# A change to a kernel

A Trainium2 kernel in raw Bass. Each change is traced through the code before it is run; then its result is given, and at the end why.

## The inputs

The reference program's inputs, by name, type and shape:

~~~text
x: float32 [1250, 768]
src: int32 [20000]
dst: int32 [20000]
edge_type_34: int32 [20000]
L0_gnn_W1: float32 [768, 768]
L0_gnn_b1: float32 [768]
L0_gnn_W2: float32 [768, 768]
L0_gnn_b2: float32 [768]
L1_gnn_W_rel: float32 [34, 768, 768]
L1_gnn_W_root: float32 [768, 768]
L1_gnn_b_rgcn: float32 [768]
L1_gnn_W_gcn: float32 [768, 768]
L1_gnn_b_gcn: float32 [768]
L2_gnn_W1: float32 [768, 768]
L2_gnn_att_src1: float32 [768]
L2_gnn_att_dst1: float32 [768]
L2_gnn_b1: float32 [768]
L2_gnn_W2: float32 [768, 768]
L2_gnn_att_src2: float32 [768]
L2_gnn_att_dst2: float32 [768]
L2_gnn_b2: float32 [768]
L3_gnn_W: float32 [768, 768]
L3_gnn_b: float32 [768]
~~~

## The kernel

This version passes the check below. Parts that the changes do not touch are left out, as marked.

~~~python
from contextlib import ExitStack
import concourse.bass as bass
from concourse import mybir
P = 128
F32 = mybir.dt.float32
F32R = mybir.dt.float32r
I32 = mybir.dt.int32
U16 = mybir.dt.uint16
BF16 = mybir.dt.bfloat16
ALU = mybir.AluOpType
ACT = mybir.ActivationFunctionType
AX = mybir.AxisListType
ds = bass.ds
FAR = 1.0e30
EPS = 1.0e-5
SLOPE = 0.2
QUAD = 4
class EdgeSems:
    def __init__(self, sem):
        self.pads = sem("pre_pads")
        self.const = sem("pre_const")
        self.zeros = sem("pre_zeros")
        self.rows = sem("pre_rows")
        self.rows2 = sem("pre_rows2")
        self.floats = sem("pre_floats")
        self.turned = sem("pre_turned")
# ... lines 27 to 36 left out
        self.recs = sem("pre_recs")
        self.rec_ready = sem("pre_rec_ready")
        self.rec_copy = sem("pre_rec_copy")
        self.chain = sem("pre_chain")
class AdjSems:
    def __init__(self, sem):
# ... lines 43 to 46 left out
        self.turned = sem("adj_turned")
        self.copied = sem("adj_copied")
        self.inv = sem("adj_inv")
        self.root = sem("adj_root")
        self.dinv = sem("adj_dinv")
# ... lines 52 to 58 stand in the diff
        self.act = sem("ln0_act")
        self.chain = sem("ln0_chain")
class RelSems:
    def __init__(self, sem):
        self.addr = sem("rel_addr")
# ... lines 64 to 69 stand in the diff
        self.mm = sem("rel_mm")
        self.ybuf = sem("rel_ybuf")
        self.yout = sem("rel_yout")
        self.stored = sem("rel_stored")
class SumSems:
    def __init__(self, sem):
        self.bias = sem("sum_bias")
        self.copied = sem("sum_copied")
        self.turned = sem("sum_turned")
# ... lines 79 to 82 left out
        self.ylow = sem("sum_ylow")
        self.ymm = sem("sum_ymm")
        self.ofree = sem("sum_ofree")
# ... lines 86 to 90 left out
        self.turned = sem(f"{name}_turned")
# ... lines 92 to 97 left out
        self.chain = sem(f"{name}_chain")
# ... lines 99 to 101 left out
        self.copied, self.turned, self.high, self.low, self.mm, self.ohigh, self.ofree = sems
        self.first, self.last = first, first + tiles
class Aggregation:
    def __init__(self, sem, name, sems, first, tiles, residual, normed, attention):
        self.high, self.low, self.mm, self.ofree = sems
        self.first, self.last = first, first + tiles
        self.bias = sem(f"{name}_bias")
# ... lines 109 to 118 left out
def gnn_stack(nc, A, out):
    x, src, dst, rel = A["x"], A["src"], A["dst"], A["edge_type_34"]
    N, D = x.shape
    E = src.shape[0]
    NR = A["L1_gnn_W_rel"].shape[0]
    KB = D // P
    KG = KB // 2
    HF = D // 2
    NT = -(-N // P)
    NP = NT * P
    EC = -(-E // P)
    ECP = -(-(EC + QUAD - 1) // QUAD) * QUAD
    EFULL = E // P
    ELAST = E - EFULL * P
    CH = NR + (E - 1) // P
    CH += CH % 2
    RC = CH + 1
    YROWS = ECP * P + P
    LASTROWS = N - (NT - 1) * P
    assert D % (2 * P) == 0 and NT % 2 == 0 and NR % 2 == 0 and KB == 6 and ELAST > 0
    x_state = nc.dram_tensor("x_state", (NP, D), F32).ap()
    h_table = nc.dram_tensor("h_table", (NP, D), F32).ap()
    records = nc.dram_tensor("records", (P * RC, 2), I32).ap()
    messages = nc.dram_tensor("messages", (YROWS, D), F32).ap()
    inv_table = nc.dram_tensor("inv_table", (NP * NR, 1), F32).ap()
    with ExitStack() as ctx:
        def sb(name, shape, dt):
            return ctx.enter_context(nc.sbuf_tensor(name, shape, dt))
        def sem(name):
            return ctx.enter_context(nc.semaphore(name))
        adj = sb("adj", [P, NT, NP], U16)
        h_act = sb("h_act", [P, NT, D], F32)
        xw = sb("xw", [P, 2, NT, D], F32R)
        w_a = sb("w_a", [P, 2, KB, D], F32R)
# ... lines 153 to 160 stand in the diff
        ident_bf = sb("ident_bf", [P, P], BF16)
        ones_r = sb("ones_r", [P, 2], F32R)
        consts = sb("consts", [P, 3], F32)
# ... lines 164 to 176 stand in the diff
        ctl_col = sb("ctl_col", [1, NT], I32)
        deg = sb("deg", [P, NT], F32)
        dinv = sb("dinv", [P, NT], F32)
        att = sb("att", [P, 2, NT], F32)
        att_two = sb("att_two", [P, 2, 1], F32)
        seg_max = sb("seg_max", [P, 2, NT], F32)
        stats = sb("stats", [P, 2, 6], F32)
        mv = sb("mv", [P, 5], F32)
        att_s, att_d = att[:, 0, :], att[:, 1, :]
        w_edge = w_index[:].bitcast(F32)
# ... lines 187 to 192 left out
        y_part = xw[:, :, 0:QUAD, :]
# ... lines 194 to 199 left out
        eq_tile = h_flat[:, 0:NT * ECP].rearrange("p (t j) -> p t j", t=NT)
        eq_work = h_flat[:, NT * ECP:2 * NT * ECP].rearrange("p (t j) -> p t j", t=NT)
        ohw = P + NP + NR
        oh = h_flat[:, n_eq:n_eq + ohw].bitcast(BF16).rearrange("p (u n) -> p u n", u=2)
        adj_t = rows_flat[:, 0:NP]
        logit = [rows_flat[:, g * (NP // 2):(g + 1) * (NP // 2)].rearrange("p (s d) -> p s d", d=P) for g in range(2)]
# ... lines 206 to 213 stand in the diff
        agg_flat = agg_w[:].rearrange("p a s d -> p (a s d)")
        zero_rows = agg_flat.bitcast(F32)[:, 0:3 * D].rearrange("p (r d) -> p r d", d=D)
        stage_a = rows_flat[:, 0:3 * P].bitcast(I32).rearrange("p (a n) -> p a n", a=3)
        stage_b = rows_flat[0:32, 3 * P:6 * P].bitcast(I32).rearrange("p (a n) -> p a n", a=3)
# ... lines 218 to 225 left out
        before = h_flat[:, work0 + 3 * ECP:work0 + 3 * ECP + P]
        ps = ctx.enter_context(nc.psum_tensor("ps", [P, 8, 512], F32))
# ... lines 228 to 233 left out
        def acc_out(u):
            return ps[:, 2 + 2 * u:4 + 2 * u, 0:HF]
        def halves(ap):
            return ap.rearrange("p (h n) -> p h n", h=2)
        LIST = ["L0a", "L0b"] + ["rel"] * NR + ["root", "L1", "L2a", "L2b", "L3"]
        w_no = {n: LIST.index(n) for n in ("L0a", "L0b", "rel", "root", "L1", "L2a", "L2b", "L3")}
        w_land = [sem(f"w_land{h}") for h in range(2)]
# ... lines 241 to 251 stand in the diff
        t_sems = [sem(f"t_{n}") for n in ("copied", "turned", "high", "low", "mm", "ohigh", "ofree")]
        g_sems = [sem(f"g_{n}") for n in ("high", "low", "mm", "ofree")]
        RESID = ("L0b", "L1", "L2b", "L3")
        T = {n: Transform(t_sems, i * NT, NT) for i, n in enumerate(STAGES)}
        G = {n: Aggregation(sem, "g" + n, g_sems, i * NT, NT, n in RESID, n != "L3", n in ("L2a", "L2b"))
             for i, n in enumerate(STAGES)}
        S = {n: ScoreSems(sem, "s" + n) for n in ("L2a", "L2b")}
# ... lines 259 to 265 stand in the diff
        DENSE = {"L0a": "L0_gnn_W1", "L0b": "L0_gnn_W2", "root": "L1_gnn_W_root", "L1": "L1_gnn_W_gcn",
                 "L2a": "L2_gnn_W1", "L2b": "L2_gnn_W2", "L3": "L3_gnn_W"}
        QMAX = NT * (ECP // QUAD)
        BH = NT // 2
        def tile_pairs(eng, body):
            with eng.Fori(0, NT // 2 - 1) as i:
                for u in range(2):
                    body(2 * i + u, u, True, True)
            body(NT - 2, 0, True, False)
            body(NT - 1, 1, False, False)
# ... lines 276 to 278 left out
        def quads(eng, t):
            q0, q1 = bounds(eng, ctl_quad, t, QMAX)
            return q0, q1, eng.value_load(ctl_col[0:1, ds(t, 1)], min_val=0, max_val=EC - 1)
        def column(c0, q, q0, k, last=ECP - 1):
            return nc.s_assert_within(c0 + q * QUAD + k - q0 * QUAD, 0, last,
                                      skip_runtime_bounds_check_because="a tile's quads end within the padded columns")
        def tile_rows(ap, t):
            return ap[:, ds(t, 1), :].rearrange("p a d -> p (a d)")
# ... lines 287 to 289 left out
        def _(sp):
            for a, v in enumerate((src, dst, rel)):
                sp.dma_start(stage_a[:, a, :], v[0:P * P].rearrange("(j i) -> j i", i=P)).then_inc(pre.rows, 16)
            sp.wait_ge(pre.pads, 1)
            for a, v in enumerate((src, dst, rel)):
                sp.dma_start(stage_b[0:EFULL - P, a, :], v[P * P:EFULL * P].rearrange("(j i) -> j i", i=P))\
                  .then_inc(pre.rows2, 16)
                sp.dma_start(stage_b[EFULL - P:EFULL - P + 1, a, 0:ELAST], v[EFULL * P:E].rearrange("(j i) -> j i", j=1))\
# ... lines 298 to 312 stand in the diff
            def dense_weights(n, w):
                for h in range(2):
                    sp.wait_ge(w_low, 2 * n - 1 + h)
# ... lines 316 to 322 stand in the diff
                    sp.wait_ge(g.xout, 16 * t)
                    if n != "L3":
                        sp.wait_ge(g.norm, t)
                    sp.dma_start(xtile, x_state[ds(t * P, P), :]).then_inc(g.xin, 16)
                    sp.wait_ge(g.xadd, t + 1)
                    if n != "L3":
                        sp.dma_start(x_state[ds(t * P, P), :], xtile).then_inc(g.xout, 16)
                    elif more:
                        sp.dma_start(out[ds(t * P, P), :], xtile).then_inc(g.xout, 16)
                    else:
                        sp.dma_start(out[t * P:N, :], xtile[0:LASTROWS, :]).then_inc(g.xout, 16)
                    if n == "L0b":
                        sp.wait_ge(g.table, 16 * t)
                        sp.wait_ge(g.act, t + 1)
                        sp.dma_start(h_table[ds(t * P, P), :], tile_rows(h_act, t)).then_inc(g.table, 16)
                tile_pairs(sp, one)
                sp.wait_ge(g.xout, 16 * NT)
                if n == "L0b":
                    sp.wait_ge(g.table, 16 * NT)
            sp.wait_ge(pre.eq_done, 1)
            for h in range(2):
                half_weights(h, A[DENSE["L0a"]])
# ... lines 345 to 357 stand in the diff
            bias_row(BIAS["L0b"], G["L0b"].bias, G["L0a"].ofree, G["L0a"].last + 2)
            w_rel = A["L1_gnn_W_rel"]
            dense_weights(w_no["rel"], w_rel[0])
            residual_tiles("L0b")
            with sp.Fori(1, NR) as r:
                for h in range(2):
                    sp.wait_ge(w_low, r * 2 + (w_no["rel"] * 2 - 1 + h))
                    sp.dma_start(w_raw[:, 3 * h:3 * h + 3, :],
# ... lines 366 to 381 stand in the diff
                half_weights(h, A[DENSE["L1"]])
            bias_row(BIAS["L1"], G["L1"].bias, Q.ofree, NT + 2)
            dense_weights(w_no["L2a"], A[DENSE["L2a"]])
            residual_tiles("L1")
            for n, last, nxt in (("L2a", "L1", "L2b"), ("L2b", "L2a", "L3")):
                sp.wait_ge(G[last].ofree, G[last].last + 2)
                if n == "L2a":
                    sp.wait_ge(G[last].norm, NT)
                for k, part in enumerate(("src", "dst")):
                    a = A[f"L2_gnn_att_{part}{1 if n == 'L2a' else 2}"]
                    sp.dma_start(att_rows[k], a.rearrange("(a d) -> a d", a=1).broadcast_to([P, D])).then_inc(S[n].att_row, 16)
# ... lines 393 to 401 left out
        def _(pool):
# ... lines 403 to 414 left out
            pool.iota(node_of[:], pattern=[[P, NT]], base=0, channel_multiplier=1,
                      allow_small_or_imprecise_dtypes=True).then_inc(pre.const, 1)
            pool.iota(col_no, pattern=[[1, ECP]], base=0, channel_multiplier=0,
                      allow_small_or_imprecise_dtypes=True).then_inc(pre.const, 1)
            pool.iota(col_up, pattern=[[1, ECP]], base=1, channel_multiplier=0,
                      allow_small_or_imprecise_dtypes=True).then_inc(pre.const, 1)
            pool.iota(col_down, pattern=[[-1, ECP]], base=ECP, channel_multiplier=0,
                      allow_small_or_imprecise_dtypes=True).then_inc(pre.const, 1)
            pool.memset(w_index[:], 0).then_inc(pre.const, 1)
            pool.wait_ge(pre.const, 13)
            pool.affine_select(out=ident[:], in_=ident[:], compare_op=ALU.not_equal, fill=1.0, base=0,
                               pattern=[[-1, P]], channel_multiplier=1).then_inc(pre.const, 1)
# ... lines 427 to 433 stand in the diff
            pool.wait_ge(pre.recs, 16)
# ... lines 435 to 445 stand in the diff
                for k in range(4):
                    put(4 * i + k, k, i)
            for j in range((EC - 1) // 4 * 4, EC):
# ... lines 449 to 493 stand in the diff
            def split_high(n, slot, after, count):
                act.wait_ge(after, count)
                for h in range(2):
                    act.wait_ge(w_land[h], n * 16 + 16)
                    act.activation(w_slot[slot][:, 0, 3 * h:3 * h + 3, :], w_raw[:, 3 * h:3 * h + 3, :], ACT.Copy)\
                       .then_inc(w_high, 1)
            def turn_high(s, t, busy):
                for g in range(KG):
                    act.wait_ge(s.turned, KG * t + (g + 1))
                    if busy:
                        act.wait_ge(s.mm, KG * t + (g + 1 - KG))
                    act.activation(h_t[:, 0, 2 * g:2 * g + 2, :], turn_group(g).rearrange("p (k n) -> p k n", k=2), ACT.Copy)\
                       .then_inc(s.high, 1)
            def transform(n):
                s = T[n]
                turn_high(s, s.first, False)
                def one(t, u, more, _):
# ... lines 511 to 513 left out
                    act.activation(halves(tile_rows(xw[:, 0], t)), acc_out(u), ACT.Copy,
                                   scale=dinv[:, ds(t, 1)] if n not in S else 1.0).then_inc(s.ohigh, 1)
# ... lines 516 to 537 left out
            def agg_gat(n):
                g, s = G[n], S[n]
                act.wait_ge(T[n].ofree, T[n].last + 2)
                for k in range(2 * NT):
                    if k >= 2:
                        act.wait_ge(s.best, k - 1)
                    act.activation(pen[:, k % 2, :], adj[:, k // 2, (k % 2) * (NP // 2):(k % 2 + 1) * (NP // 2)], ACT.Relu,
                                   bias=consts[:, 1:2], scale=-FAR).then_inc(s.pen, 1)
                def weights(t, busy):
                    act.wait_ge(s.row, t + 1)
                    for k in range(2):
                        if busy:
                            act.wait_ge(g.low, 2 * t + (2 * g.first + k - 1))
                        for b in range(BH):
                            ins = act.activation(logit[k][:, b, :], score_row(t, 0), ACT.Identity,
                                                 bias=att_s[:, BH * k + b:BH * k + b + 1])
# ... lines 554 to 589 left out
            act.sem_inc(R.yout, 2)
            act.wait_ge(G["L0b"].mm, 2 * G["L0b"].last)
            turn_high(R, 0, False)
            with act.Fori(0, NR // 2) as i:
                for u in range(2):
                    r = 2 * i + u
                    c0, c1 = bounds(act, ctl_rel, r, CH)
                    split_high(r + (w_no["rel"] + 1), 1 - u, R.mm, c0 * KG)
                    with act.Fori(c0, c1) as c:
# ... lines 599 to 605 stand in the diff
                    act.wait_ge(Q.turned, KG * t + (g + 1))
                    act.wait_ge(Q.mm, KG * t)
                    act.activation(h_t[:, 0, 2 * g:2 * g + 2, :], turn_group(g).rearrange("p (k n) -> p k n", k=2), ACT.Copy)\
                       .then_inc(Q.high, 1)
# ... lines 610 to 619 stand in the diff
            split_high(w_no["L2a"], 0, T["L1"].mm, KG * T["L1"].last)
            agg_gcn("L1")
            transform("L2a")
            split_high(w_no["L2b"], 0, T["L2a"].mm, KG * T["L2a"].last)
# ... lines 624 to 630 left out
        def _(dve):
# ... lines 632 to 647 left out
            def transform(n):
# ... lines 649 to 653 left out
                if n in S:
                    dve.wait_ge(S[n].att_row, 32)
                def one(t, u, more, _):
                    if more:
                        dve.wait_ge(s.turned, KG * t + KG * s.first)
                        copy(t + 1, 1 - u)
                        turn_low(s, t + (s.first + 1))
                    dve.wait_ge(s.ohigh, t + (s.first + 1))
                    ins = dve.scalar_tensor_tensor(
                        halves(tile_rows(xw[:, 1], t)), acc_out(u), 1.0 if n in S else dinv[:, ds(t, 1)],
# ... lines 664 to 670 stand in the diff
                    ins.then_inc(s.ofree, 1)
                    if n in S:
                        dve.wait_ge(s.ofree, t + (s.first + 3))
                        dve.tensor_copy(att[:, :, ds(t, 1)], att_two[:]).then_inc(S[n].kept, 1)
# ... lines 675 to 685 stand in the diff
                dve.wait_ge(s.chain, wait_chain + 2)
                dve.wait_ge(s.stat, t + 1)
                dve.tensor_scalar(tile_rows(h_act, t), xtile, mv[:, 0:1], mv[:, 3:4], ALU.subtract, ALU.mult)\
                   .then_inc(s.norm, 1)
            def finish(n, t, u):
                g = G[n]
                dve.wait_ge(g.mm, 2 * t + 2 * (g.first + 1))
                scale = dinv[:, ds(t, 1)]
                if n in S:
# ... lines 695 to 701 stand in the diff
                    dve.wait_ge(g.ofree, t + (g.first + 3))
                    dve.sem_inc(g.norm, 1)
                    return
                dve.wait_ge(g.ofree, t + (g.first + 3))
                dve.wait_ge(g.xin, t * 16 + 16)
# ... lines 707 to 713 stand in the diff
                    for k in range(2):
                        dve.wait_ge(g.high, 2 * t + (2 * g.first + k + 1))
                        b = slice(BH * k, BH * (k + 1))
# ... lines 717 to 719 left out
                if n == STAGES[0]:
                    dve.sem_inc(g.ofree, 2)
                dve.wait_ge(g.bias, 16)
# ... lines 723 to 865 left out
            with dve.Fori(0, NT) as t:
# ... lines 867 to 869 left out
                q0, q1, c0 = quads(dve, t)
                with dve.Fori(q0, q1) as q:
                    for k in range(QUAD):
                        j = column(c0, q, q0, k)
                        o = oh[:, k % 2]
                        dve.wait_ge(C.mm, q * QUAD + (k + 1))
                        dve.tensor_scalar(o[:, 0:P], iota_n[:, ds(t * P, P)], edge[:, 1, ds(j, 1)], None, ALU.is_equal)
                        dve.tensor_scalar(o[:, P:P + NP], iota_n[:], edge[:, 0, ds(j, 1)], None, ALU.is_equal)
                        dve.tensor_scalar(o[:, P + NP:ohw], iota_n[:, 0:NR], edge[:, 2, ds(j, 1)], None, ALU.is_equal)\
                           .then_inc(C.hot, 1)
                dve.wait_ge(C.evac, t + 1)
# ... lines 881 to 894 stand in the diff
            split_low(w_no["L0b"], 0)
            agg_gcn("L0a")
            dve.wait_ge(G["L0a"].act, NT)
# ... lines 898 to 904 stand in the diff
                    c0, c1 = bounds(dve, ctl_rel, r, CH)
# ... lines 906 to 911 stand in the diff
            dve.sem_inc(Q.ylow, QUAD)
            with dve.Fori(0, NT) as t:
                dve.wait_ge(Q.turned, KG * t)
                dve.tensor_copy(rows[:, 0, :], tile_rows(h_act, t)).then_inc(Q.copied, 1)
                turn_low(Q, t)
                q0, q1, c0 = quads(dve, t)
                with dve.Fori(q0, q1) as q:
                    for k in range(QUAD):
                        j = column(c0, q, q0, k)
# ... lines 921 to 930 stand in the diff
            transform("L1")
            split_low(w_no["L2a"], 0)
            agg_gcn("L1")
            dve.wait_ge(G["L1"].act, NT)
# ... lines 935 to 937 left out
            dve.wait_ge(G["L2a"].act, NT)
# ... lines 939 to 941 left out
            dve.wait_ge(G["L2b"].act, NT)
# ... lines 943 to 945 left out
        def _(pe):
            def turn(s, tile):
                for g in range(KG):
                    for k in (2 * g, 2 * g + 1):
                        ins = pe.transpose(turn_out(k), tile[:, k * P:(k + 1) * P], ident[:])
                    ins.then_inc(s.turned, 1)
            def products(s, t, g, w, acc, stop):
                pe.wait_ge(s.low, KG * t + (g + 1))
                for k in (2 * g, 2 * g + 1):
                    for a, b in ((0, 0), (0, 1), (1, 0)):
                        for h in range(2):
                            ins = pe.matmul(acc(h), h_t[:, a, k, :], w[:, b, k, h * HF:(h + 1) * HF],
# ... lines 958 to 975 left out
            def aggregate(n):
                g = G[n]
                gat = n in S
                def rows_of_scores(t):
                    pe.wait_ge(S[n].diag, t + 1)
                    for which in range(2):
                        ins = pe.matmul(score_row(t, which), ones[:], diag[:, which * P:(which + 1) * P], start=True, stop=True)
                    ins.then_inc(S[n].row, 1)
                if gat:
                    s = S[n]
                    pe.wait_ge(s.best, 2 * NT)
                    for t in range(NT):
                        ins = pe.transpose(ps_flat[:, t * P:(t + 1) * P], low_best[:, t * P:(t + 1) * P], ident[:])
                    ins.then_inc(s.turned, 1)
                    rows_of_scores(0)
                def one(t, u, more, _):
                    if gat and more:
                        rows_of_scores(t + 1)
                    for k in range(2):
# ... lines 995 to 997 left out
                        for b in range(BH * k, BH * (k + 1)):
                            for a, c in ((0, 0), (0, 1), (1, 0)):
                                first, last = b == 0 and a == 0 and c == 0, b == NT - 1 and a == 1
                                for h in range(2):
                                    ins = pe.matmul(ps[:, 2 + 2 * u + h, 0:HF], agg_w[:, a, b, :],
                                                    xw[:, c, b, h * HF:(h + 1) * HF], start=first, stop=last,
                                                    skip_group_check=True)
                                if gat and c == 0:
                                    ins = pe.matmul(ps[:, 2 + 2 * u, HF:HF + 2], agg_w[:, a, b, :], ones_r[:],
# ... lines 1007 to 1011 left out
            for a in range(3):
                pe.transpose(ps[:, 0, a * P:(a + 1) * P], float_a[:, a, :], ident[:])
                ins = pe.transpose(ps[:, 1, a * 32:(a + 1) * 32], float_b[:, a, :], ident[0:32, 0:32])
# ... lines 1015 to 1023 left out
            pe.matmul(ps[:, 4, 64:64 + NR], ones[:], own, start=True, stop=True, skip_group_check=True).then_inc(pre.prefix, 1)
            cuts = [(0, 512), (512, 1024), (1024, NP + NR)]
            pe.wait_ge(pre.rec_ready, 1)
            pe.sem_inc(C.mm, 2)
            with pe.Fori(0, NT) as t:
                pe.wait_ge(C.self_hot, t + 1)
                pe.wait_ge(C.evac, t)
# ... lines 1031 to 1037 stand in the diff
                        pe.wait_ge(C.hot, q * QUAD + (k + 1))
                        for lo, hi in cuts:
                            ins = pe.matmul(ps_flat[:, lo:hi], oh[:, k % 2, 0:P], oh[:, k % 2, P + lo:P + hi],
                                            start=False, stop=True, skip_group_check=True)
                        ins.then_inc(C.mm, 1)
                pe.wait_ge(C.evac, t + 1)
                pe.wait_ge(C.copied, t)
                for b in range(NT):
                    ins = pe.transpose(ps_flat[:, 3 * 512 + b * P:3 * 512 + (b + 1) * P], adj_t[:, b * P:(b + 1) * P], ident[:])
                ins.then_inc(C.turned, 1)
            pe.wait_ge(C.copied, NT)
            transform("L0a")
            aggregate("L0a")
            transform("L0b")
# ... lines 1052 to 1069 stand in the diff
                        products(R, c, 2, w_slot[u], rel_acc(c), True)
            chunks = pe.value_load(ctl_rel[0:1, NR:NR + 1], min_val=1, max_val=CH)
            pe.wait_ge(R.low, chunks * KG + KG)
            pe.wait_ge(R.yout, chunks + 2)
            pe.wait_ge(w_low, 2 * (w_no["root"] + 1))
            pe.sem_inc(Q.ymm, QUAD)
            with pe.Fori(0, NT) as t:
                pe.wait_ge(Q.copied, t + 1)
                pe.wait_ge(Q.low, KG * t)
                turn(Q, rows[:, 0, :])
# ... lines 1080 to 1086 stand in the diff
                        pe.wait_ge(Q.ylow, q * QUAD + (k + 1 + QUAD))
                        for b in range(2):
                            for h in range(2):
                                ins = pe.matmul(rel_acc(t)(h), agg_w[:, 0, k, :], y_part[:, b, k, h * HF:(h + 1) * HF],
                                                start=False, stop=True, skip_group_check=True)
                        ins.then_inc(Q.ymm, 1)
# ... lines 1093 to 1115 left out
~~~

## The check

Each version is built for the chip and then run in the instruction-level simulator with its race detector on. The run must end, and the outputs must be finite and agree with the reference within bounds. A version can fail by a data race, a semaphore race, a deadlock, NaN or inf, wrong values, a read of memory that it has not written, or a refusal by the build. The simulator fills memory that was never written with NaN and refuses most reads of bytes that still belong to an earlier tile.

## Change 1, to the kernel above

~~~diff
--- before.py
+++ after.py
@@ -52,7 +52,6 @@
         self.chain = sem("adj_chain")
 class NormSems:
     def __init__(self, sem):
-        self.land = sem("ln0_land")
         self.stat = sem("ln0_stat")
         self.root = sem("ln0_root")
         self.norm = sem("ln0_norm")
@@ -64,6 +63,7 @@
         self.got = sem("rel_got")
         self.wgot = sem("rel_wgot")
         self.wkept = sem("rel_wkept")
+        self.copied = sem("rel_copied")
         self.turned = sem("rel_turned")
         self.high = sem("rel_high")
         self.low = sem("rel_low")
@@ -153,8 +153,8 @@
         w_raw = sb("w_raw", [P, KB, D], F32)
         agg_w = sb("agg_w", [P, 2, NT, P], F32R)
         h_t = sb("h_t", [P, 2, KB, P], F32R)
-        rows = sb("rows", [P, 3, D], F32)
-        bias = sb("bias", [P, D], F32)
+        rows = sb("rows", [P, 4, D], F32)
+        bias = rows[:, 3, :]
         iota_n = sb("iota_n", [P, NP], U16)
         ident = sb("ident", [P, P], F32)
         ones = sb("ones", [P, P], F32)
@@ -164,13 +164,12 @@
         node_of = sb("node_of", [P, NT], F32)
         edge = sb("edge", [P, 3, ECP], F32)
         rec_out = sb("rec_out", [P, ECP, 3], I32)
-        rec_in = sb("rec_in", [P, RC, 2], I32)
+        rec_in = sb("rec_in", [P, RC + 2, 2], I32)
         rec_stage = sb("rec_stage", [P, 4, 3], I32)
-        gather_at = sb("gather_at", [P, 1], I32)
-        scatter_at = sb("scatter_at", [P, 2], I32)
-        w_index = sb("w_index", [P, RC + 1], I32)
-        w_at = sb("w_at", [P, 1], I32)
-        w_got = sb("w_got", [P, 1], F32)
+        at_flat = rec_stage[:].rearrange("p a w -> p (a w)")
+        gather_at, w_at, scatter_at = at_flat[:, 0:1], at_flat[:, 1:2], at_flat[:, 2:4]
+        w_got = at_flat[:, 4:5].bitcast(F32)
+        w_index = sb("w_index", [P, RC + 2], I32)
         ctl_rel = sb("ctl_rel", [1, NR + 2], I32)
         ctl_half = sb("ctl_half", [1, 2], I32)
         ctl_quad = sb("ctl_quad", [1, NT + 1], I32)
@@ -206,8 +205,7 @@
         low_best = rows_flat[:, 0:NP]
         pen = rows_flat[:, NP:NP + NP // 2].bitcast(BF16).rearrange("p (u n) -> p u n", u=2)
         xtile = rows[:, 2, :]
-        att_rows = [xtile, bias[:]]
-        y_raw = [w_raw[:, 2 * b:2 * b + 2, :] for b in range(2)]
+        att_rows = [xtile, bias]
         agg_f = agg_w[:].bitcast(F32)
         self_hot = rows_flat[:, NP:NP + (NP + NR) // 2].bitcast(BF16)
         diag = rows_flat[:, NP:NP + 2 * P]
@@ -241,11 +239,12 @@
         w_high = sem("w_high")
         w_low = sem("w_low")
         pre = EdgeSems(sem)
-        x_copy, x_zero, y_zero = sem("x_copy"), sem("x_zero"), sem("y_zero")
+        x_land = [sem(f"x_land{u}") for u in range(2)]
+        x_copy, zeroed = sem("x_copy"), sem("zeroed")
         rec_slot = [sem(f"rec_slot{k}") for k in range(4)]
         rec_back = sem("rec_back")
         inv_store = sem("inv_store")
-        pool_turn, dve_turn, pe_turn = sem("pool_turn"), sem("dve_turn"), sem("pe_turn")
+        turn_taken = sem("turn_taken")
         C = AdjSems(sem)
         LN = NormSems(sem)
         STAGES = ("L0a", "L0b", "L1", "L2a", "L2b", "L3")
@@ -259,7 +258,7 @@
         R = RelSems(sem)
         y_store = [sem(f"y_store{u}") for u in range(2)]
         Q = SumSems(sem)
-        y_land = [sem(f"y_land{b}") for b in range(2)]
+        y_land = [sem(f"y_land{b}") for b in range(QUAD)]
         block = ctx.enter_context(nc.Block())
         BIAS = {"L0a": "L0_gnn_b1", "L0b": "L0_gnn_b2", "L1": "L1_gnn_b_gcn", "L2a": "L2_gnn_b1", "L2b": "L2_gnn_b2",
                 "L3": "L3_gnn_b"}
@@ -298,15 +297,15 @@
                   .then_inc(pre.rows2, 16)
             sp.dma_start(x_state[0:N, :], x).then_inc(x_copy, 16)
             sp.wait_ge(pre.zeros, 1)
-            sp.dma_start(x_state[N:NP, :], zero_rows[0:NP - N, 0, :]).then_inc(x_zero, 16)
+            sp.dma_start(x_state[N:NP, :], zero_rows[0:NP - N, 0, :]).then_inc(zeroed, 16)
             at = E
             while at < ECP * P:
                 n = min(ECP * P - at, 3 * 80)
                 sp.dma_start(messages[at:at + n, :].rearrange("(p r) d -> p r d", r=3), zero_rows[0:n // 3, :, :])\
-                  .then_inc(y_zero, 16)
+                  .then_inc(zeroed, 16)
                 at += n
             sp.wait_ge(pre.filled, 1)
-            sp.dma_start(records.rearrange("(p c) w -> p c w", p=P), rec_in[:]).then_inc(pre.recs, 16)
+            sp.dma_start(records.rearrange("(p c) w -> p c w", p=P), rec_in[:, 0:RC, :]).then_inc(pre.recs, 16)
             def half_weights(h, w):
                 sp.dma_start(w_raw[:, 3 * h:3 * h + 3, :], w[3 * h * P:3 * (h + 1) * P, :].rearrange("(k p) d -> p k d", p=P))\
                   .then_inc(w_land[h], 16)
@@ -316,7 +315,7 @@
                     half_weights(h, w)
             def bias_row(name, signal, after, count):
                 sp.wait_ge(after, count)
-                sp.dma_start(bias[:], A[name].rearrange("(a d) -> a d", a=1).broadcast_to([P, D])).then_inc(signal, 16)
+                sp.dma_start(bias, A[name].rearrange("(a d) -> a d", a=1).broadcast_to([P, D])).then_inc(signal, 16)
             def residual_tiles(n):
                 g = G[n]
                 def one(t, u, more, _):
@@ -345,13 +344,14 @@
             sp.wait_ge(C.inv, NT)
             sp.dma_start(inv_table.rearrange("(t p r) a -> p t (r a)", p=P, r=NR), inv_cnt).then_inc(inv_store, 16)
             sp.wait_ge(x_copy, 16)
-            sp.wait_ge(x_zero, 16)
-            sp.wait_ge(y_zero, 16 * 2)
+            sp.wait_ge(zeroed, 16 * 3)
             sp.wait_ge(C.turned, NT)
-            def first_norm(t, u, more, _):
-                sp.wait_ge(LN.norm, t)
-                sp.dma_start(xtile, x_state[ds(t * P, P), :]).then_inc(LN.land, 16)
-            tile_pairs(sp, first_norm)
+            for u in range(2):
+                sp.dma_start(rows[:, 1 + u, :], x_state[u * P:(u + 1) * P, :]).then_inc(x_land[u], 16)
+            with sp.Fori(1, NT // 2) as i:
+                for u in range(2):
+                    sp.wait_ge(LN.norm, 2 * i + (u - 1))
+                    sp.dma_start(rows[:, 1 + u, :], x_state[ds(i * (2 * P) + u * P, P), :]).then_inc(x_land[u], 16)
             sp.wait_ge(inv_store, 16)
             bias_row(BIAS["L0a"], G["L0a"].bias, C.dinv, 1)
             dense_weights(w_no["L0b"], A[DENSE["L0b"]])
@@ -366,16 +366,15 @@
                                  w_rel[ds(r, 1), 3 * h * P:3 * (h + 1) * P, :].rearrange("a (k p) d -> p (a k) d", p=P))\
                       .then_inc(w_land[h], 16)
             dense_weights(w_no["root"], A[DENSE["root"]])
-            bias_row("L1_gnn_b_rgcn", Q.bias, G["L0b"].ofree, G["L0b"].last + 2)
             sp.wait_ge(w_low, 2 * (w_no["root"] + 1))
-            sp.wait_ge(R.stored, 1)
+            bias_row("L1_gnn_b_rgcn", Q.bias, R.stored, 1)
             with sp.Fori(0, NT) as t:
                 q0, q1, c0 = quads(sp, t)
                 with sp.Fori(q0, q1) as q:
-                    for b in range(2):
-                        j = column(c0, q, q0, 2 * b, ECP - 2)
-                        sp.wait_ge(Q.ylow, q * QUAD + 2 * b + 2)
-                        sp.dma_start(y_raw[b], messages[ds(j * P, 2 * P), :].rearrange("(a p) d -> p a d", p=P))\
+                    for b in range(QUAD):
+                        j = column(c0, q, q0, b)
+                        sp.wait_ge(Q.ylow, q * QUAD + b + 1)
+                        sp.dma_start(w_raw[:, b, :], messages[ds(j * P, P), :])\
                           .then_inc(y_land[b], 16)
             sp.wait_ge(Q.ofree, NT + 2)
             for h in range(2):
@@ -427,7 +426,7 @@
             pool.affine_select(out=before[:], in_=before[:], compare_op=ALU.is_gt, fill=0.0, base=0,
                                pattern=[[1, P]], channel_multiplier=-1).then_inc(pre.const, 1)
             pool.memset(rec_in[:, :, 0:1], 0).then_inc(pre.const, 1)
-            pool.iota(rec_in[:, :, 1:2], pattern=[[0, RC], [1, 1]], base=ECP * P, channel_multiplier=1).then_inc(pre.const, 1)
+            pool.iota(rec_in[:, :, 1:2], pattern=[[0, RC + 2], [1, 1]], base=ECP * P, channel_multiplier=1).then_inc(pre.const, 1)
             pool.iota(rec_out[:, :, 2:3], pattern=[[P, ECP], [1, 1]], base=0, channel_multiplier=1).then_inc(pre.const, 1)
             pool.wait_ge(pre.const, 18)
             pool.sem_inc(pre.filled, 1)
@@ -435,11 +434,11 @@
             pool.wait_ge(pre.rec_ready, 1)
             def put(j, k, turn):
                 pool.wait_ge(rec_slot[k], 16 * turn)
-                pool.sem_inc(pool_turn, 1)
+                pool.sem_inc(turn_taken, 1)
                 pool.tensor_copy(rec_stage[:, k, :], rec_out[:, ds(j, 1), :].rearrange("p a w -> p (a w)"))\
                     .then_inc(pre.rec_copy, 1)
                 pool.wait_ge(pre.rec_copy, j + 1)
-                pool.sem_inc(pool_turn, 1)
+                pool.sem_inc(turn_taken, 1)
                 pool.indirect_dma_start(out=records, out_offset=bass.IndirectOffsetOnAxis(rec_stage[:, k, 0:1], 0),
                                         in_=rec_stage[:, k, 1:3], in_offset=None).then_inc(rec_slot[k], 16)
             with pool.Fori(0, (EC - 1) // 4) as i:
@@ -449,45 +448,49 @@
                 put(j, j % 4, j // 4)
             for k in range(4):
                 pool.wait_ge(rec_slot[k], 16 * len(range(k, EC, 4)))
-            pool.dma_start(rec_in[:], records.rearrange("(p c) w -> p c w", p=P)).then_inc(rec_back, 16)
+            pool.dma_start(rec_in[:, 0:RC, :], records.rearrange("(p c) w -> p c w", p=P)).then_inc(rec_back, 16)
             pool.wait_ge(inv_store, 16)
             pool.wait_ge(rec_back, 16)
             pool.wait_ge(G["L0b"].table, 16 * NT)
             def gather(c, copied):
-                pool.tensor_copy(gather_at[:], rec_in[:, ds(c, 1), 0:1].rearrange("p a w -> p (a w)")).then_inc(R.addr, 1)
-                pool.tensor_copy(w_at[:], w_index[:, ds(c, 1)]).then_inc(R.addr, 1)
+                pool.tensor_copy(gather_at, rec_in[:, ds(c, 1), 0:1].rearrange("p a w -> p (a w)")).then_inc(R.addr, 1)
+                pool.tensor_copy(w_at, w_index[:, ds(c, 1)]).then_inc(R.addr, 1)
                 pool.wait_ge(R.addr, copied)
-                pool.sem_inc(pool_turn, 1)
-                pool.indirect_dma_start(out=rows[:, 0, :], out_offset=None, in_=h_table,
-                                        in_offset=bass.IndirectOffsetOnAxis(gather_at[:], 0)).then_inc(R.got, 16)
-                pool.indirect_dma_start(out=w_got[:], out_offset=None, in_=inv_table,
-                                        in_offset=bass.IndirectOffsetOnAxis(w_at[:], 0)).then_inc(R.wgot, 16)
+                pool.sem_inc(turn_taken, 1)
+                pool.indirect_dma_start(out=rows[:, 1, :], out_offset=None, in_=h_table,
+                                        in_offset=bass.IndirectOffsetOnAxis(gather_at, 0)).then_inc(R.got, 16)
+                pool.indirect_dma_start(out=w_got, out_offset=None, in_=inv_table,
+                                        in_offset=bass.IndirectOffsetOnAxis(w_at, 0)).then_inc(R.wgot, 16)
+            def keep(c):
+                pool.wait_ge(R.wgot, c * 16 + 16)
+                pool.sem_inc(turn_taken, 1)
+                pool.tensor_copy(w_edge[:, ds(c, 1)], w_got).then_inc(R.wkept, 1)
+                pool.wait_ge(R.wkept, c + 1)
+                pool.sem_inc(turn_taken, 1)
+                pool.wait_ge(R.copied, c + 1)
+                pool.sem_inc(turn_taken, 1)
             gather(0, 2)
+            keep(0)
+            gather(1, 4)
             pairs = pool.value_load(ctl_half[0:1, 0:1], min_val=1, max_val=CH // 2)
             with pool.Fori(0, pairs) as i:
                 for u in range(2):
                     c = 2 * i + u
-                    pool.wait_ge(R.wgot, c * 16 + 16)
-                    pool.sem_inc(pool_turn, 1)
-                    pool.tensor_copy(w_edge[:, ds(c, 1)], w_got[:]).then_inc(R.wkept, 1)
-                    pool.wait_ge(R.wkept, c + 1)
-                    pool.sem_inc(pool_turn, 1)
-                    pool.wait_ge(R.turned, KG * c + KG)
-                    pool.sem_inc(pool_turn, 1)
-                    gather(c + 1, 3 * c + 4)
+                    keep(c + 1)
+                    gather(c + 2, 3 * c + 6)
                     pool.wait_ge(y_store[u], 16 * i)
                     pool.sem_inc(R.ybuf, 1)
                     pool.tensor_copy(scatter_at[:, u:u + 1], rec_in[:, ds(c, 1), 1:2].rearrange("p a w -> p (a w)"))\
                         .then_inc(R.addr, 1)
-                    pool.wait_ge(R.addr, 3 * c + 5)
-                    pool.sem_inc(pool_turn, 1)
+                    pool.wait_ge(R.addr, 3 * c + 7)
+                    pool.sem_inc(turn_taken, 1)
                     pool.wait_ge(R.yout, c + 3)
-                    pool.sem_inc(pool_turn, 1)
+                    pool.sem_inc(turn_taken, 1)
                     pool.indirect_dma_start(out=messages, out_offset=bass.IndirectOffsetOnAxis(scatter_at[:, u:u + 1], 0),
-                                            in_=rows[:, 1 + u, :], in_offset=None).then_inc(y_store[u], 16)
-            for s, n in ((y_store[0], 0), (y_store[1], 0), (R.got, 16), (R.wgot, 16)):
-                pool.wait_ge(s, pairs * (32 if n else 16) + n)
-                pool.sem_inc(pool_turn, 1)
+                                            in_=rows[:, 2 + u, :], in_offset=None).then_inc(y_store[u], 16)
+            for s, n, more in ((y_store[0], 16, 0), (y_store[1], 16, 0), (R.got, 32, 32), (R.wgot, 32, 32)):
+                pool.wait_ge(s, pairs * n + more)
+                pool.sem_inc(turn_taken, 1)
             pool.sem_inc(R.stored, 1)
         @block.scalar
         def _(act):
@@ -599,7 +602,7 @@
                         turn_high(R, c + 1, True)
                         act.wait_ge(R.mm, c * KG + KG)
                         act.wait_ge(R.ybuf, c + 1)
-                        act.activation(rows[:, ds(c % 2 + 1, 1), :].rearrange("p a (h n) -> p (a h) n", h=2),
+                        act.activation(rows[:, ds(c % 2 + 2, 1), :].rearrange("p a (h n) -> p (a h) n", h=2),
                                        ps[:, ds(c % 2 * 2 + 2, 2), 0:HF], ACT.Copy).then_inc(R.yout, 1)
             with act.Fori(0, NT) as t:
                 for g in range(KG):
@@ -610,10 +613,10 @@
                 q0, q1, c0 = quads(act, t)
                 with act.Fori(q0, q1) as q:
                     for k in range(QUAD):
-                        act.wait_ge(y_land[k // 2], q * 16 + 16)
+                        act.wait_ge(y_land[k], q * 16 + 16)
                         act.wait_ge(Q.ymm, q * QUAD + (k + 1))
                         j = column(c0, q, q0, k)
-                        act.activation(y_part[:, 0, k, :], y_raw[k // 2][:, k % 2, :], ACT.Copy,
+                        act.activation(y_part[:, 0, k, :], w_raw[:, k, :], ACT.Copy,
                                        scale=w_edge[:, ds(j, 1)]).then_inc(Q.yhigh, 1)
             split_high(w_no["L1"], 0, Q.mm, KG * NT)
             transform("L1")
@@ -664,7 +667,7 @@
                         halves(tile_rows(xw[:, 0], t).bitcast(F32)), ALU.mult, ALU.subtract)
                     if n in S:
                         dve.wait_ge(S[n].kept, t)
-                        dve.sem_inc(dve_turn, 1)
+                        dve.sem_inc(turn_taken, 1)
                         for k in range(2):
                             ins = dve.tensor_tensor_reduce(halves(agg_flat[:, k * D:(k + 1) * D]), acc_out(u), halves(att_rows[k]),
                                                            1.0, 0.0, ALU.mult, ALU.add, att_two[:, k, :])
@@ -675,11 +678,11 @@
                 if n == STAGES[0]:
                     dve.sem_inc(s.ofree, 2)
                 tile_pairs(dve, one)
-            def normalize(s, t, chain, wait_chain):
+            def normalize(s, t, xtile, wait_chain):
                 dve.bn_stats(stats[:, 0, :], xtile[:, 0:HF])
                 dve.bn_stats(stats[:, 1, :], xtile[:, HF:D]).then_inc(s.chain, 1)
                 dve.wait_ge(s.chain, wait_chain + 1)
-                dve.sem_inc(dve_turn, 1)
+                dve.sem_inc(turn_taken, 1)
                 dve.bn_aggr(mv[:, 0:2], stats[:].rearrange("p a b -> p (a b)")).then_inc(s.stat, 1)
                 dve.wait_ge(s.root, t + 1)
                 dve.reciprocal(mv[:, 3:4], mv[:, 2:3]).then_inc(s.chain, 1)
@@ -695,7 +698,7 @@
                     dve.reciprocal(mv[:, 4:5], ps[:, 2 + 2 * u, HF:HF + 1]).then_inc(g.chain, 1)
                     dve.wait_ge(g.chain, (3 * t if n in RESID else t) + 1)
                     scale = mv[:, 4:5]
-                ins = dve.scalar_tensor_tensor(halves(tile_rows(h_act, t)), acc_out(u), scale, halves(bias[:]),
+                ins = dve.scalar_tensor_tensor(halves(tile_rows(h_act, t)), acc_out(u), scale, halves(bias),
                                                ALU.mult, ALU.add)
                 ins.then_inc(g.ofree, 1)
                 if n not in RESID:
@@ -707,7 +710,7 @@
                 dve.tensor_tensor(xtile, xtile, tile_rows(h_act, t), ALU.add).then_inc(g.xadd, 1)
                 if n != "L3":
                     dve.wait_ge(g.xadd, t + 1)
-                    normalize(g, t, None, 3 * t + 1 if n in S else 2 * t)
+                    normalize(g, t, xtile, 3 * t + 1 if n in S else 2 * t)
             def agg_gcn(n):
                 g = G[n]
                 def low(t):
@@ -881,14 +884,14 @@
                 inv = tile_rows(inv_cnt, t)
                 dve.tensor_scalar(inv, ps_flat[:, NP:NP + NR], 1.0, None, ALU.max).then_inc(C.chain, 1)
                 dve.wait_ge(C.chain, t + 1)
-                dve.sem_inc(dve_turn, 1)
+                dve.sem_inc(turn_taken, 1)
                 dve.reciprocal(inv, inv).then_inc(C.inv, 1)
             dve.wait_ge(C.root, 1)
             dve.reciprocal(dinv[:], small[:, 7, 0:NT]).then_inc(C.dinv, 1)
             split_low(w_no["L0a"], 0)
             def first_norm(t, u, more, _):
-                dve.wait_ge(LN.land, t * 16 + 16)
-                normalize(LN, t, None, 2 * t)
+                dve.wait_ge(x_land[u], t * 8 + 16 - 8 * u)
+                normalize(LN, t, rows[:, 1 + u, :], 2 * t)
             tile_pairs(dve, first_norm)
             dve.wait_ge(LN.act, NT)
             transform("L0a")
@@ -898,7 +901,14 @@
             transform("L0b")
             split_low(w_no["rel"], 0)
             agg_gcn("L0b")
+            def copy_rows(c):
+                dve.wait_ge(R.turned, KG * c)
+                dve.wait_ge(R.got, 16 * c + 16)
+                dve.tensor_copy(rows[:, 0, :], rows[:, 1, :]).then_inc(R.copied, 1)
+            dve.wait_ge(R.got, 16)
+            dve.tensor_copy(rows[:, 0, :], rows[:, 1, :]).then_inc(R.copied, 1)
             turn_low(R, 0)
+            copy_rows(1)
             with dve.Fori(0, NR // 2) as i:
                 for u in range(2):
                     r = 2 * i + u
@@ -906,6 +916,9 @@
                     split_low(r + (w_no["rel"] + 1), 1 - u)
                     with dve.Fori(c0, c1) as c:
                         turn_low(R, c + 1)
+                        copy_rows(c + 2)
+            chunks = dve.value_load(ctl_rel[0:1, NR:NR + 1], min_val=1, max_val=CH)
+            dve.wait_ge(R.copied, chunks + 2)
             dve.wait_ge(Q.bias, 16)
             dve.wait_ge(G["L0b"].act, NT)
             dve.sem_inc(Q.ofree, 2)
@@ -921,10 +934,10 @@
                         dve.wait_ge(Q.ymm, q * QUAD + (k + 1))
                         dve.tensor_scalar(agg_w[:, 0, k, :], iota_n[:, ds(t * P, P)], edge[:, 1, ds(j, 1)], None, ALU.is_equal)
                         dve.wait_ge(Q.yhigh, q * QUAD + (k + 1))
-                        dve.scalar_tensor_tensor(y_part[:, 1, k, :], y_raw[k // 2][:, k % 2, :], w_edge[:, ds(j, 1)],
+                        dve.scalar_tensor_tensor(y_part[:, 1, k, :], w_raw[:, k, :], w_edge[:, ds(j, 1)],
                                                  y_part[:, 0, k, :].bitcast(F32), ALU.mult, ALU.subtract).then_inc(Q.ylow, 1)
                 dve.wait_ge(Q.ymm, q1 * QUAD + QUAD)
-                dve.tensor_tensor(halves(tile_rows(h_act, t)), ps[:, ds(t % 2 * 2 + 2, 2), 0:HF], halves(bias[:]), ALU.add)\
+                dve.tensor_tensor(halves(tile_rows(h_act, t)), ps[:, ds(t % 2 * 2 + 2, 2), 0:HF], halves(bias), ALU.add)\
                    .then_inc(Q.ofree, 1)
             dve.wait_ge(Q.ofree, NT + 2)
             split_low(w_no["L1"], 0)
@@ -1031,7 +1044,7 @@
                 pe.wait_ge(C.inv, t)
                 for lo, hi in cuts:
                     pe.matmul(ps_flat[:, lo:hi], ident_bf[:], self_hot[:, lo:hi], start=True, stop=False, skip_group_check=True)
-                pe.sem_inc(pe_turn, 1)
+                pe.sem_inc(turn_taken, 1)
                 q0, q1 = bounds(pe, ctl_quad, t, QMAX)
                 with pe.Fori(q0, q1) as q:
                     for k in range(QUAD):
@@ -1052,18 +1065,18 @@
             aggregate("L0b")
             def rel_acc(c):
                 return lambda h: ps[:, ds(c % 2 * 2 + (2 + h), 1), 0:HF]
-            pe.wait_ge(R.got, 16)
+            pe.wait_ge(R.copied, 1)
             turn(R, rows[:, 0, :])
             with pe.Fori(0, NR // 2) as i:
                 for u in range(2):
                     r = 2 * i + u
                     pe.wait_ge(w_low, r * 2 + 2 * (w_no["rel"] + 1))
-                    pe.sem_inc(pe_turn, 1)
+                    pe.sem_inc(turn_taken, 1)
                     c0, c1 = bounds(pe, ctl_rel, r, CH)
                     with pe.Fori(c0, c1) as c:
                         pe.wait_ge(R.yout, c + 1)
                         products(R, c, 0, w_slot[u], rel_acc(c), True)
-                        pe.wait_ge(R.got, c * 16 + 32)
+                        pe.wait_ge(R.copied, c + 2)
                         pe.wait_ge(R.low, c * KG + KG)
                         turn(R, rows[:, 0, :])
                         products(R, c, 1, w_slot[u], rel_acc(c), True)
@@ -1080,7 +1093,7 @@
                 pe.wait_ge(Q.ofree, t + 1)
                 for g in range(KG):
                     products(Q, t, g, w_a, rel_acc(t), False)
-                pe.sem_inc(pe_turn, 1)
+                pe.sem_inc(turn_taken, 1)
                 q0, q1 = bounds(pe, ctl_quad, t, QMAX)
                 with pe.Fori(q0, q1) as q:
                     for k in range(QUAD):
~~~

### Trace

1. Hunks in order.
- Semaphore classes: `LN.land` goes, `R.copied` comes.
- Buffers: `rows` grows to 4 blocks and `bias` becomes `rows[:, 3, :]`. `rec_in` and `w_index` get RC+2 columns. `gather_at`, `w_at`, `scatter_at`, `w_got` become columns 0, 1, 2:4, 4 of `rec_stage`.
- Views: `att_rows` uses the new `bias`; `y_raw` goes.
- Semaphores: `x_land[2]`, `zeroed`, `turn_taken`, and `y_land[4]`.
- SP: zero fills on `zeroed`; the first norm loads alternate `rows[:,1]`/`rows[:,2]`; the rgcn bias follows `R.stored`; message loads are one block each.
- Pool: gather into `rows[:,1]`, `keep`, one more gather ahead, scatter from `rows[:,2+u]`.
- ACT: output to `rows[:, c%2+2]`, `y_land[k]`.
- DVE: `normalize` takes its tile, `copy_rows`, a final wait. PE waits on `R.copied`.

2. `zeroed`: one x_state fill plus the message fills. The old wait `y_zero, 16 * 2` gives two of those, so 3 DMAs give 48, and the wait is 48. A full total cannot be met by partial completions. `turn_taken` is incremented by three engines, but no printed line waits on it, and the names it replaces were not waited on in the diff either, so no wait can be met by the wrong increment.

3. First norm. DVE waits `t * 8 + 16 - 8 * u`. t=0: 16. t=1,u=1: 16. t=2: 32. t=3: 32. Last two: 8·NT each, where NT/2 loads per slot give 8·NT. SP reloads slot u for tile 2i+u after `LN.norm >= 2i+u-1`; i=1,u=0 waits 1 (tile 0 done), u=1 waits 2. Each slot has one DMA in flight per semaphore, as the Trainium skill's DMA page asks ("one semaphore per in-flight slot").

4. Does removing the round trip through SP expose `mv` or `stats`? `bn_stats` of t+1 may now start straight after the `tensor_scalar` of t. `stats` was read by `bn_aggr` of t, which completed before `s.root >= t+1` (ACT follows `s.stat`), waited by DVE. `mv[:,0:2]` is rewritten by `bn_aggr` of t+1 only after `wait_chain + 1`, an increment of the later `bn_stats`. The Trainium skill's PSUM page states VectorE's queue is strict FIFO, and the kernel already lets the second `bn_stats` increment cover the first one. `mv[:,2]` is rewritten by ACT after that `bn_aggr`. Closed.

5. `rows[:,1]` overlaps `adj_t` at 0:NP. SP waits `C.turned, NT` first, after every transpose that reads `adj_t`; `self_hot` was read by PE matmuls earlier in the same queue. The definition of `inv_cnt` is left out. The cuts put NP+NR above 1024 and the rows views up to NP+(NP+NR)/2 are taken, so any tail placement would already have met the old xtile load.

6. Pool counts. `gather(0,2)`, `keep(0)`, `gather(1,4)`: addr reaches 2, then 4. c=0: gather(2) reaches 6 = 3c+6, scatter address 7 = 3c+7. c=1: 9 and 10, matching. `keep(c+1)` waits wgot 16(c+2), wkept c+2, copied c+2. Hence `gather_at`, `w_at`, `w_got` and `rows[:,1]` are all finished with before gather(c+2): `R.copied` c+2 comes after `R.got` 16(c+2).

7. Loop ends. The old waits on `R.yout` and `R.got` force 2·pairs = chunks. Last c = chunks-1: gather(chunks+1), at most CH+1, inside RC+2 = CH+3 columns. Column RC of `rec_in` holds 0 from the full memset, and `w_index` is wholly memset, so both indices are written and valid. Gathers total chunks+2; final got/wgot wait is 32·pairs+32 = 16(chunks+2). Equal.

8. DVE and PE. First copy: `R.copied`=1; PE turns, `R.turned`=3. `copy_rows(1)` waits 3 and got 32: copied=2. In trip c PE waits copied c+2, turns, turned 3(c+2); DVE `copy_rows(c+2)` waits exactly 3(c+2) and got 16(c+3). At c=chunks-1 it waits turned 3(chunks+1), the total of PE's turns. The final wait chunks+2 equals the copies and orders the next write of `rows[:,0]`.

9. Can this circle? DVE in trip c waits for gather(c+2); Pool issues it after `R.yout` of chunk c-1. That needs PE products of c-1, whose low parts and weight split DVE did earlier, and ACT `turn_high` of chunk c, already turned. ACT's split for the next relation waits for earlier products and for `w_land`, whose load follows DVE's earlier splits. At c=0, DVE waits turned 3 before its next `split_low`; PE's first turn needs only copied 1. No cycle.

10. ACT now writes chunk 0 to `rows[:,2]`, the L0b `xtile`. Is SP's last `x_state` store ordered before it? ACT runs `split_high(r + rel + 1, ...)` before its c loop, waiting `w_land`; that load is issued after residual_tiles ended with `sp.wait_ge(g.xout, 16 * NT)`. This closes it. `rows[:,3]`, the L0b bias, is read by `finish` before DVE's `turn_low(R, 0)`, which PE and then ACT follow.

11. Scatter reuse: `y_store[u] >= 16*i` precedes both `R.ybuf` and the overwrite of `scatter_at[:,u]`. The rgcn bias lands after `R.stored`, which follows both `y_store` totals, and DVE waits `Q.bias`. The message loads come after that same SP wait. The `rec_stage` alias begins after all `rec_slot` totals.

12. Sum stage: `Q.ylow` starts at 4. q=0,b waits 1..4; q=1,b waits 5+b, which is slot b consumed. ACT waits `y_land[k]` q·16+16; DVE follows `Q.yhigh`. j ≤ ECP-1 and both sides are [P,D]. The next bias and weights wait `Q.ofree, NT+2`.

13. Attention: `pen` ends at 1.5·NP. Block 3 starts at 2304, so with NP=1280 (ends 1920) nothing reaches `bias`. Space: rows +3072 bytes, bias -3072, small tensors +20 and -20. The four columns keep one partition stride, as the existing indirect offsets from `rec_stage` do.

14. Nothing found stays open. The riskiest new access is ACT's write of `rows[:,2]` for chunk 0, ordered by the `w_land` wait behind `g.xout`; next is the `rows[:,0]`/`rows[:,1]` hand-over, closed by `R.turned` and `R.copied`. The forecast is a pass, with the left-out layout lines as the remaining doubt.

Verdict before the run: it passes the check (chance of passing: 82 in 100).

### Result

The version passed the check.

## Why change 1 passed

A near version failed with a data race:

~~~text
RaceCondition: Single-core race (core 0)
WRITE(rows) without proper synchronization with prior op WRITE(rows) which is DVE instruction #1674, but this WRITE is only synchronized with DVE instructions through #1670.
Prior Instruction I-3691 : DVE TensorCopy wait:S[rel_got]>=R[DVE_tmp_3688] out=[dt.float32@rows_set:[[3072, 128], [1, 768]]] in=[dt.float32@rows_set+768:[[3072, 128], [1, 768]]]  update:S[rel_copied]++1
Current Instruction I-3708 : DVE TensorCopy out=[dt.float32@rows_set:[[3072, 128], [1, 768]]] in=[dt.float32@h_act_set:R[DVE_tmp_3713][[7680, 128], [1, 768]]]  update:S[sum_copied]++1
  Fil
~~~

From that version to this one:

~~~diff
--- before.py
+++ after.py
@@ -918,4 +918,6 @@
                         turn_low(R, c + 1)
                         copy_rows(c + 2)
+            chunks = dve.value_load(ctl_rel[0:1, NR:NR + 1], min_val=1, max_val=CH)
+            dve.wait_ge(R.copied, chunks + 2)
             dve.wait_ge(Q.bias, 16)
             dve.wait_ge(G["L0b"].act, NT)
~~~

The hand-over of `rows[:, 0, :]` from the relation stage to the sum stage is where this change could most easily break. Before the change, Pool's gather wrote that block. Now DVE writes it with `dve.tensor_copy(rows[:, 0, :], rows[:, 1, :]).then_inc(R.copied, 1)`, and the last such copy, made in the last trip for index `chunks + 1`, is one that PE never reads. The next DVE write to the same block is the sum stage's `dve.tensor_copy(rows[:, 0, :], tile_rows(h_act, t)).then_inc(Q.copied, 1)`.

The near version lacks `dve.wait_ge(R.copied, chunks + 2)`. Its message names exactly this pair: I-3691, updating `rel_copied`, and I-3708, updating `sum_copied`, both DVE TensorCopy writes of `rows`. It says the second is synchronised with DVE only through #1670, while the first is #1674. By the message, then, the checker does not take two writes on DVE's queue as ordered by the queue alone.

The count is exact: one copy before `copy_rows(1)`, that one, and one `copy_rows(c + 2)` for each of `chunks` trips give `chunks + 2`. The wait is therefore met only when the last copy has completed. PE waits for `R.copied` only up to `c + 2`, at most `chunks + 1`, so no PE step covers the final copy.

On a chip. No chip run of this version is shown, and a pass in the simulator leaves that open.

The trace in hindsight. The forecast was right. Step 8 decided it: it counts the copies and says the final wait "orders the next write of `rows[:,0]`", which is the pair in the near version's message. Step 14 ranks that hand-over second, behind ACT's write of `rows[:,2]`; no run shows that access failing.

Step 9 only mislabels one wait: "At c=0, DVE waits turned 3 before its next `split_low`". `copy_rows(1)`, which waits `KG * 1` = 3, stands before the loop, so it precedes the first `split_low` in it, as the step says, but it is not in the c=0 trip, which waits 6. The absence of a cycle stands.

Step 5 rested on left-out lines for `inv_cnt` and step 10 partly on order in them; the pass settles both for the simulator.

To carry over. When a block's writer moves from a DMA to a compute engine that runs one iteration ahead, check that the last extra write is waited for before the next stage writes the same block, even on the same engine.
